# A change to a kernel

A Trainium2 kernel in raw Bass. Each change is traced through the code before it is run; then its result is given, and at the end why.

## The inputs

From the reference program:

~~~python
kernel_name = 'mk_decoder_postln_d1_seqx_r4_68b6b9'
~~~

The reference program's inputs, by name, type and shape:

~~~text
x: float32 [16, 112, 256]
ctx_1024: float32 [16, 375, 256]
L0_attn_ln0_w: float32 [256]
L0_attn_ln0_b: float32 [256]
L0_attn_ln1_w: float32 [4, 256]
L0_attn_ln1_b: float32 [4, 256]
L0_attn_ln2_w: float32 [4, 256]
L0_attn_ln2_b: float32 [4, 256]
L0_attn_time_decay: float32 [4, 256]
L0_attn_time_first: float32 [4, 256]
L0_attn_tmk: float32 [4, 256]
L0_attn_tmv: float32 [4, 256]
L0_attn_tmr: float32 [4, 256]
L0_attn_Wk: float32 [4, 256, 256]
L0_attn_Wv: float32 [4, 256, 256]
L0_attn_Wr: float32 [4, 256, 256]
L0_attn_Wo: float32 [4, 256, 256]
L0_attn_cmk: float32 [4, 256]
L0_attn_cmr: float32 [4, 256]
L0_attn_Wck: float32 [4, 1024, 256]
L0_attn_Wcv: float32 [4, 256, 1024]
L0_attn_Wcr: float32 [4, 256, 256]
L0_xattn_Wq: float32 [256, 256]
L0_xattn_bq: float32 [256]
L0_xattn_Wk: float32 [256, 256]
L0_xattn_bk: float32 [256]
L0_xattn_Wv: float32 [256, 256]
L0_xattn_bv: float32 [256]
L0_xattn_Wp: float32 [256, 256]
L0_xattn_bp: float32 [256]
L0_ffn_w_router: float32 [256, 8]
L0_ffn_w_gating: float32 [256, 8]
L0_ffn_w_gate: float32 [8, 256, 1024]
L0_ffn_w_up: float32 [8, 256, 1024]
L0_ffn_w_down: float32 [8, 1024, 256]
~~~

## The kernel

This version passes the check below. Parts that the changes do not touch are left out, as marked.

~~~python
from contextlib import ExitStack
import concourse.bass as bass
from concourse import mybir
from concourse.alu_op_type import AluOpType as ALU
FP32 = mybir.dt.float32
F32R = mybir.dt.float32r
ACT = mybir.ActivationFunctionType
AX = mybir.AxisListType
P = 128
B, T, C = 16, 112, 256
L, F = 4, 1024
CB = C // P
G = 4
GROUPS = B // G
STEPS = L * GROUPS
# ... lines 16 to 21 stand in the diff
PRM = {n: i for i, n in enumerate(NAMES)}
NPRM = len(NAMES)
S = 375
STILES = 3
ST = S // STILES
CG = 2
H, D = 16, 16
E = 8
FB = F // P // 2
WH = 2 * CB * FB * P + FB * C
GATE_TEMP = 0.1
N = B * T
TILES = N // P
# ... lines 35 to 38 left out
def route(pe, out, g, tiles):
    for i, k in enumerate(tiles):
# ... lines 41 to 50 left out
def load_half(engine, raw, io, e, h, loaded):
    f = slice(h * FB * P, (h + 1) * FB * P)
    for j, name in enumerate(("w_gate", "w_up")):
# ... lines 54 to 61 left out
def rwkv_phase(nc, g, io):
    ctx = ExitStack()
    with ctx:
        def sb(name, shape, dt=FP32):
            return ctx.enter_context(nc.sbuf_tensor(name, shape, dt))
        def sem(name):
            return ctx.enter_context(nc.semaphore(name))
        x = g["x"]
        ident = g["ident"]
        wk, wv, wr, wo, wcr = (sb(n, [P, CB, C]) for n in ("wk", "wv", "wr", "wo", "wcr"))
        stage = g["stage"]
        wckh, wckl = sb("wckh", [P, CB * F], F32R), sb("wckl", [P, CB * F], F32R)
        wcvh, wcvl = sb("wcvh", [P, SPLIT * C], F32R), sb("wcvl", [P, SPLIT * C], F32R)
        wcv = sb("wcv", [P, (F // P - SPLIT) * C])
        prm = sb("prm", [P, L, CB, NPRM])
# ... lines 77 to 84 stand in the diff
        rstd = {k: sb(f"rstd{k}", [T, G]) for k in (0, 1, 2)}
        shift = sb("shift", [T, G])
        h = {1: sb("h1", [P, CB, G, T1]), 2: sb("h2", [P, CB, G, T1])}
        diff = sb("diff", [P, CB, G, T])
        mixed = {n: sb("mix_" + n, [P, CB, G, T]) for n in ("k", "v", "r", "ck", "cr")}
        kp = sb("kp", [P, CB, G, T1])
        v = sb("v", [P, CB, G, T])
        th = sb("th", [P, CB, G, T])
        pp = sb("pp", [P, CB, G, T1])
        reset = sb("reset", [P, G, T1])
# ... lines 95 to 101 stand in the diff
        bb = sb("bb", [P, CB, G, T1])
        ckh, ckl = sb("ckh", [P, CB, G * T], F32R), sb("ckl", [P, CB, G * T], F32R)
        kf = [sb(f"kf{i}", [P, 2, G * T]) for i in range(4)]
        kfh, kfl = sb("kfh", [P, SPLIT, G * T], F32R), sb("kfl", [P, SPLIT, G * T], F32R)
        cth = sb("cth", [T, G, C])
        pair = [ctx.enter_context(nc.psum_tensor(f"pair{i}", [P, 2, 512], FP32)) for i in range(4)]
        params_in = sem("params_in")
        x_in = [sem(f"x_in{c}") for c in range(GROUPS)]
        wexp_done, w_ready = sem("wexp_done"), sem("w_ready")
        w_in = {n: sem("w_in_" + n) for n in ("k", "v", "r", "o", "cr", "cv")}
        stage_in, whi_ready, wlo_ready = sem("stage_in"), sem("whi_ready"), sem("wlo_ready")
        const_set = sem("const_set")
        lnstat = {k: sem(f"lnstat{k}") for k in (0, 1, 2)}
        lnlog = {k: sem(f"lnlog{k}") for k in (0, 1, 2)}
        lny0 = {k: sem(f"lny0{k}") for k in (0, 1, 2)}
        xn_ready = {k: sem(f"xn_ready{k}") for k in (1, 2)}
        turned = {k: sem(f"turned{k}") for k in (1, 2)}
        h_ready = {k: sem(f"h_ready{k}") for k in (1, 2)}
        shift_ready = sem("shift_ready")
# ... lines 121 to 127 stand in the diff
        ck_done, relu_done, square_done = sem("ck_done"), sem("relu_done"), sem("square_done")
        kfh_ready, kfl_ready = sem("kfh_ready"), sem("kfl_ready")
        cr_done, cth_ready = sem("cr_done"), sem("cth_ready")
        cv_done, cq_done, x_done = sem("cv_done"), sem("cq_done"), sem("x_done")
        dve_step = sem("dve_step")
        KVR = (1, 2, 0)
        HIDDEN = (1, 0, 2, 1)
        def valid(m):
            return 0 <= m < STEPS
        block = ctx.enter_context(nc.Block())
        @block.gpsimd
        def _(pool):
            for t in (h[1], h[2], e1b, e2b, aa):
                pool.memset(t[:, :, :, 0:1], 0.0).then_inc(const_set, 1)
            pool.memset(kp[:, :, :, 0:1], NEVER).then_inc(const_set, 1)
            pool.memset(eps[:], EPS).then_inc(const_set, 1)
            pool.memset(reset[:], 0.0).then_inc(const_set, 1)
            pool.memset(ident[:], 0.0).then_inc(const_set, 1)
            pool.wait_ge(const_set, 9)
            pool.memset(reset[:, :, 0:1], 2 * NEVER).then_inc(const_set, 1)
            pool.affine_select(out=ident[:], in_=ident[:], compare_op=ALU.not_equal, fill=1.0, base=0,
                               pattern=[[-1, P]], channel_multiplier=1).then_inc(const_set, 1)
        @block.sync
        def _(sp):
            xv = io["x"].rearrange("b t c -> t b c")
            for c in range(GROUPS):
                sp.dma_start(x[:, c * G:(c + 1) * G, :], xv[:, c * G:(c + 1) * G, :]).then_inc(x_in[c], 16)
                if c == 0:
                    sp.dma_start(ln0w[:], io["ln0_w"].partition_broadcast(T)).then_inc(params_in, 16)
                    sp.dma_start(ln0b[:], io["ln0_b"].partition_broadcast(T)).then_inc(params_in, 16)
                    sp.dma_start(prm[:, :, :, 0:NPRM - 1], io["prm"]).then_inc(params_in, 16)
            uses = (("k", wk, kvr_done, 3), ("v", wv, kvr_done, 3), ("r", wr, kvr_done, 3), ("o", wo, wo_done, 1),
                    ("cr", wcr, cr_done, 1), ("cv", wcv, cv_done, 2))
            def load_stage(l, name):
# ... lines 162 to 166 left out
                if name == "cv":
                    w = w[:, 0:SPLIT * C]
# ... lines 169 to 184 left out
        def _(dve):
            steps = [0]
            def did(ins):
                ins.then_inc(dve_step, 1)
                steps[0] += 1
                return steps[0]
            def after(n):
                dve.wait_ge(dve_step, n)
            def chunk(m):
                c = m % GROUPS
                return x[:, c * G:(c + 1) * G, :]
# ... lines 196 to 218 stand in the diff
                if done is not None:
# ... lines 220 to 226 stand in the diff
                dve.wait_ge(x_in[m], 16)
                stats(0, xc)
# ... lines 229 to 235 stand in the diff
                n = 0
                if m:
# ... lines 238 to 243 stand in the diff
                return n
            def mix(k, m, names, params, done, n):
                after(n)
                for name, mu in zip(names, params):
                    for b in range(CB):
                        dve.scalar_tensor_tensor(mixed[name][:, b], diff[:, b], param(m, b, mu),
                                                 h[k][:, b, :, 0:T], ALU.mult, ALU.add).then_inc(done, 1)
            def flat(t):
                return t[:].rearrange("p b g t -> p (b g t)")
            def at(t, first):
                return t[:, :, :, first:first + T].rearrange("p b g t -> p (b g) t")
            def tokens(t):
                return t[:].rearrange("p b g t -> p (b g) t")
            def wkv_arguments(m):
                n = 0
                if m % GROUPS == 0:
                    for b in range(CB):
                        n = did(dve.tensor_scalar(decay[:, b], reset[:], param(m, b, "w"), None, ALU.add))
                    after(n)
                dve.wait_ge(k_out, m + 1)
                n = did(dve.tensor_tensor_scan(flat(pp), flat(decay), flat(kp), 0.0, ALU.add, ALU.max))
                du = rw[m % 2]
# ... lines 266 to 274 stand in the diff
                dve.wait_ge(v_out, m + 1)
                n = did(dve.tensor_tensor(at(aa, 1), at(e2b, 1), tokens(v), ALU.mult))
                after(n)
# ... lines 278 to 308 stand in the diff
                return did(dve.tensor_tensor(xc.rearrange("p (i g) c -> p i (g c)", i=2),
                                             xc.rearrange("p (i g) c -> p i (g c)", i=2), pair[0][0:T], ALU.add))
            def low_ck(m):
                dve.wait_ge(ckh_ready, m + 1)
                dve.tensor_tensor(ckl[:], mixed["ck"][:].rearrange("p b g t -> p b (g t)"), ckh[:], ALU.subtract)\
                    .then_inc(ckl_ready, 1)
            def low_kf(m, j):
                dve.wait_ge(kfh_ready, SPLIT // 2 * m + j + 1)
                dve.tensor_tensor(kfl[:, 2 * j:2 * j + 2], kf[j][:], kfh[:, 2 * j:2 * j + 2], ALU.subtract)\
                    .then_inc(kfl_ready, 1)
            def low_weights(n, tile, high, used, count):
                dve.wait_ge(whi_ready, n + 1)
                if count:
                    dve.wait_ge(used, count)
                dve.tensor_tensor(tile[:], stage[:, 0:tile.shape[1]], high[:], ALU.subtract).then_inc(wlo_ready, 1)
            def gate_channel(m):
                for i in range(2):
# ... lines 326 to 329 left out
                    dve.scalar_tensor_tensor(cth[:, g2], cth[:, g2], 1.0,
                                             pair[3][0:T, i].rearrange("p (g c) -> p g c", c=C),
                                             ALU.add, ALU.mult).then_inc(cq_done, 1)
            def add_channel(m):
                xc = chunk(m)
                for i in range(2):
                    g2 = slice(2 * i, 2 * i + 2)
                    dve.wait_ge(cq_done, 2 * m + i + 1)
                    dve.scalar_tensor_tensor(xc[:, g2], cth[:, g2], 0.5, xc[:, g2], ALU.mult, ALU.add)\
                        .then_inc(x_done, 1)
            dve.wait_ge(const_set, 11)
# ... lines 341 to 347 stand in the diff
                    after(add_wkv(s))
                    stats(2, chunk(s))
                    if s % GROUPS == 0:
                        l = s // GROUPS
# ... lines 352 to 360 left out
                if valid(s):
                    n = difference(2, s)
                    mix(2, s, ("cr",), ("cmr",), mix2_ready, n)
                if valid(s - 1):
                    gate_channel(s - 1)
                if valid(s):
                    mix(2, s, ("ck",), ("cmk",), mix2_ready, n)
# ... lines 368 to 396 left out
        @block.scalar
        def _(act):
            def param(m, b, name):
                return prm[:, m // GROUPS, b, PRM[name]:PRM[name] + 1]
# ... lines 401 to 408 stand in the diff
                for b in range(CB):
                    act.wait_ge(turned[k], CB * m + b + 1)
                    act.activation(h[k][:, b, :, 1:T1], padded(banks[:, b, 0:G * T]), ACT.Identity,
                                   bias=param(m, b, b_), scale=param(m, b, w)).then_inc(h_ready[k], 1)
            def normalise1(m):
                act.wait_ge(shift_ready, m + 1)
                xc = x[:, (m % GROUPS) * G:(m % GROUPS + 1) * G, :]
                for i in range(G):
                    ins = act.activation(xn[1][:, i, :], xc[:, i, :], ACT.Identity, bias=shift[:, i:i + 1],
                                         scale=rstd[1][:, i:i + 1])
                ins.then_inc(xn_ready[1], 1)
            def out(m, which, dst, done, func=ACT.Copy, scale=1.0):
                act.wait_ge(kvr_done, 3 * m + which + 1)
                act.activation(dst, pair[KVR[which]][:, :, 0:G * T].rearrange("p b (g t) -> p b g t", t=T), func,
                               scale=scale).then_inc(done, 1)
            def high_ck(m):
                act.wait_ge(mix2_ready, 4 * m + 4)
                act.activation(ckh[:], mixed["ck"][:].rearrange("p b g t -> p b (g t)"), ACT.Copy).then_inc(ckh_ready, 1)
            def hidden(m, j):
# ... lines 428 to 434 left out
                act.activation(t[:], pair[HIDDEN[j]][:, :, 0:G * T], ACT.Relu).then_inc(relu_done, 1)
# ... lines 436 to 442 left out
                act.activation(kfh[:, 2 * j:2 * j + 2], t[:], ACT.Copy).then_inc(kfh_ready, 1)
            def high_weights(n, tile, used, count):
                act.wait_ge(stage_in, 16 * (n + 1))
                if count:
# ... lines 447 to 454 stand in the diff
                            .then_inc(exp_ready, 1)
# ... lines 456 to 474 stand in the diff
                    act.wait_ge(x_done, 2 * m)
                act.activation(cth[:], pair[3][0:T].rearrange("p i (g c) -> p (i g) c", c=C), ACT.Tanh,
                               scale=0.5).then_inc(cth_ready, 1)
            act.wait_ge(const_set, 11)
            act.wait_ge(params_in, 48)
# ... lines 480 to 486 stand in the diff
                    l = s // GROUPS
                    high_weights(2 * l, wckh, ck_done, 4 * GROUPS * l)
                if valid(s + 1):
# ... lines 490 to 496 left out
                if valid(s + 2):
                    norm_out(1, s + 2, pair[2], "ln1w", "ln1b")
                if valid(s):
                    norm_out(2, s, pair[0], "ln2w", "ln2b")
                if s < 0:
                    rsqrt0(1, s + 3)
                if valid(s + 2):
                    out(s + 2, 0, kp[:, :, :, 1:T1], k_out)
# ... lines 505 to 530 left out
                if s + 4 < GROUPS:
                    rsqrt0(0, s + 4)
                if valid(s):
                    hidden(s, 2)
                    hidden(s, 3)
        @block.tensor
        def _(pe):
            pe.wait_ge(const_set, 11)
            def turn(k, m, banks):
                pe.wait_ge(xn_ready[k], m + 1)
                for b in range(CB):
                    for i in range(G):
                        ins = pe.transpose(banks[:, b, i * T:(i + 1) * T], xn[k][:, i, b * P:(b + 1) * P],
                                           ident[0:T, 0:T])
                    ins.then_inc(turned[k], 1)
            def project(m, which, w, src, name):
                pe.wait_ge(w_in[name], 16 * (m // GROUPS + 1))
                for o in range(CB):
                    for b in range(CB):
                        if o == 0:
                            pe.wait_ge(mix1_ready, 6 * m + CB * which + b + 1)
# ... lines 552 to 561 stand in the diff
                return ins
            def hidden(m, j):
                banks = pair[HIDDEN[j]]
                for i in range(2):
                    n = 0
                    o = (2 * j + i) * P
                    for w, a in ((wckh, ckh), (wckl, ckh), (wckh, ckl)):
                        if i == 0 and j == 0 and a is ckl:
                            pe.wait_ge(ckl_ready, m + 1)
                        for b in range(CB):
                            ins = pe.matmul(banks[:, i, 0:G * T], w[:, b * F + o:b * F + o + P], a[:, b, :],
# ... lines 573 to 575 left out
            def channel_out(m, sequences):
                for i in sequences:
                    n = 0
                    for j in range(F // P):
# ... lines 580 to 583 left out
                        if j < SPLIT:
                            parts = [(a[:, j], w[:, j * C:(j + 1) * C]) for a, w in ((kfh, wcvh), (kfh, wcvl), (kfl, wcvh))]
                        else:
                            parts = [(kf[j // 2][:, j % 2], wcv[:, (j - SPLIT) * C:(j - SPLIT + 1) * C])]
                        for a, w in parts:
                            ins = pe.matmul(pair[3][0:T, i // 2, (i % 2) * C:(i % 2 + 1) * C], a[:, i * T:(i + 1) * T],
# ... lines 590 to 593 left out
            for s in range(-3, STEPS + 1):
                m = s
                if valid(m):
                    pe.wait_ge(w_in["o"], 16 * (m // GROUPS + 1))
                    if m:
# ... lines 599 to 605 stand in the diff
                    pe.wait_ge(w_in["cv"], 16 * (m // GROUPS + 1))
                    pe.wait_ge(cth_ready, m + 1)
                    channel_out(m, (0, 1, 2))
                m = s + 2
                if valid(m):
                    if m and s < 1:
                        pe.wait_ge(v_out, m)
                    turn(1, m, pair[2])
# ... lines 614 to 617 left out
                if valid(m):
                    turn(2, m, pair[0])
                m = s + 2
                if valid(m):
                    if m == 1:
                        pe.wait_ge(k_out, 1)
                    project(m, 0, wk, mixed["k"], "k")
                    project(m, 1, wv, mixed["v"], "v")
                    if m >= 2:
                        pe.wait_ge(h_ready[2], CB * (s + 1))
                    elif m:
                        pe.wait_ge(th_ready, 1)
                    project(m, 2, wr, mixed["r"], "r")
                m = s
                if valid(m):
# ... lines 633 to 639 stand in the diff
                        pe.wait_ge(k_out, m + 3)
                    hidden(m, 0)
                    if valid(m + 2):
                        pe.wait_ge(th_ready, m + 3)
# ... lines 644 to 649 left out
def attention_phase(nc, g, io):
    ctx = ExitStack()
    with ctx:
        def sb(name, shape, dt=FP32):
            return ctx.enter_context(nc.sbuf_tensor(name, shape, dt))
        def sem(name):
            return ctx.enter_context(nc.semaphore(name))
        x, ident = g["x"], g["ident"]
        wkv, bk, bv = g["wkv"], sb("bk", [ST, C]), sb("bv", [P, C])
# ... lines 659 to 661 left out
        k = [sb(f"k{i}", [ST, STILES, C]) for i in range(2)]
        v = [sb(f"v{i}", [ST, STILES, CB, P + 1]) for i in range(2)]
        top, total, rec = (sb(n, [ST, STILES * H]) for n in ("top", "total", "rec"))
# ... lines 665 to 667 left out
        wq, wp = sb("wq", [P, CB, C]), sb("wp", [P, CB, C])
        bq, bp = sb("bq", [T, C]), sb("bp", [T, C])
        eps = sb("eps3", [P, 1])
        xin = [sb(f"xin{i}", [T, G, C]) for i in range(2)]
        st, mv = ({i: sb(f"{n}{i}", [T, G, w]) for i in (1, 2)} for n, w in (("ast", 6), ("amv", 2)))
        lnv, y0, yy, rstd = ({i: sb(f"{n}{i}", [T, G]) for i in (1, 2)} for n in ("alnv", "ay0", "ayy", "arstd"))
        xt = sb("xt", [P, CB, G * T])
        q = sb("q", [T, G, C])
        qtop, qtotal, qrec = (sb(n, [T, G * H]) for n in ("qtop", "qtotal", "qrec"))
        qt = [sb(f"qt{i}", [P, CB, G * T]) for i in range(2)]
        den, lnden, rden = (sb(n, [P, CB, G * T]) for n in ("den", "alnden", "rden"))
        ot = sb("ot", [P, CB, G * T])
        pj = sb("pj", [T, G, C])
# ... lines 681 to 685 left out
        const_set, mask_set, bvm_ready = sem("aconst_set"), sem("mask_set"), sem("bvm_ready")
        proj_done, kv_done = sem("proj_done"), sem("kv_done")
        v_ready, arg_ready, exp_ready, k_ready = sem("v_ready"), sem("karg_ready"), sem("kexp_ready"), sem("k_ready")
# ... lines 689 to 692 left out
        lnstat, lnlog, lny0 = ({i: sem(f"{n}{i}") for i in (1, 2)} for n in ("alnstat", "alnlog", "alny0"))
# ... lines 694 to 706 left out
        def _(pool):
            pool.memset(eps[:], EPS).then_inc(const_set, 1)
            pool.memset(mask[:], 1.0).then_inc(mask_set, 1)
            for i in range(2):
                pool.memset(v[i][:, :, :, P:P + 1], 1.0).then_inc(const_set, 1)
# ... lines 712 to 746 left out
        def _(dve):
            steps = [0]
            def did(ins):
                ins.then_inc(dve_step, 1)
                steps[0] += 1
                return steps[0]
            def after(n):
                dve.wait_ge(dve_step, n)
            def chunk(c):
                return x[:, c * G:(c + 1) * G, :]
            def tiles(banks):
                return banks[0:T].rearrange("p i (g c) -> p (i g) c", c=C)
            def over_tokens(t):
                return t[:].unsqueeze(1).broadcast_to([T, G, C])
            def heads(t):
                return t[:].rearrange("p t (h d) -> p (t h) d", d=D)
            def spread(t):
                return t[:].unsqueeze(2).broadcast_to([t.shape[0], t.shape[1], D])
            def block_diagonals(s):
# ... lines 766 to 772 left out
                n = did(dve.tensor_tensor(kvm[:], ps[:, :, 0:P], mask[:].unsqueeze(1).broadcast_to([P, CB, P]), ALU.mult))
# ... lines 774 to 776 left out
                for b in range(CB):
                    dve.scalar_tensor_tensor(kvbd[:, o, b, :], bvm[:, b, :], kc[:, b:b + 1], kvm[:, b, :],
                                             ALU.mult, ALU.add).then_inc(bd_ready, 1)
            def k_arguments(s):
# ... lines 781 to 786 left out
                dve.tensor_tensor(ks[:], proj[0:ST, :, 0:C], bk[:].unsqueeze(1).broadcast_to([ST, STILES, C]),
                                  ALU.add).then_inc(kbias_done, 1)
                dve.wait_ge(kbias_done, s + 1)
                after(did(dve.tensor_reduce(top[:], heads(ks), AX.X, ALU.max)))
                dve.tensor_tensor(heads(ks), heads(ks), spread(top), ALU.subtract).then_inc(arg_ready, 1)
            def k_normalise(s):
                ks = k[s % 2]
                dve.wait_ge(exp_ready, s + 1)
                after(did(dve.tensor_reduce(total[:], heads(ks), AX.X, ALU.add)))
                after(did(dve.reciprocal(rec[:], total[:])))
                dve.tensor_tensor(heads(ks), heads(ks), spread(rec), ALU.mult).then_inc(k_ready, 1)
            def stats(i, c):
                xc = chunk(c)
                for j in range(G):
                    n = did(dve.bn_stats(st[i][:, j, :], xc[:, j, :]))
                after(n)
                for j in range(G):
                    last = dve.bn_aggr(mv[i][:, j, :], st[i][:, j, :])
                    if j < G - 1:
                        did(last)
                last.then_inc(lnstat[i], 1)
            def normalise(i, c, done):
                xc = chunk(c)
                dve.wait_ge(lny0[i], c + 1)
                after(did(dve.tensor_tensor(yy[i][:], y0[i][:], y0[i][:], ALU.mult)))
                after(did(dve.scalar_tensor_tensor(yy[i][:], mv[i][:, :, 1], EPS, yy[i][:], ALU.add, ALU.mult)))
                after(did(dve.tensor_scalar(yy[i][:], yy[i][:], -0.5, 1.5, ALU.mult, ALU.add)))
                after(did(dve.tensor_tensor(rstd[i][:], yy[i][:], y0[i][:], ALU.mult)))
                for j in range(G):
                    last = dve.tensor_scalar(xc[:, j, :], xc[:, j, :], mv[i][:, j, 0:1], rstd[i][:, j:j + 1],
                                             ALU.subtract, ALU.mult)
                    if j < G - 1:
                        did(last)
                last.then_inc(done, 1)
            def add_input(c):
                dve.wait_ge(xin_in[c % 2], 16 * (c // 2 + 1))
                dve.tensor_tensor(chunk(c), chunk(c), xin[c % 2][:], ALU.add).then_inc(sum_done, 1)
                dve.wait_ge(sum_done, c + 1)
                stats(1, c)
            def q_arguments(c):
# ... lines 827 to 829 left out
                dve.tensor_tensor(q[:], tiles(qbanks), over_tokens(bq), ALU.add).then_inc(qbias_done, 1)
                dve.wait_ge(qbias_done, c + 1)
                after(did(dve.tensor_reduce(qtop[:], heads(q), AX.X, ALU.max)))
                dve.tensor_tensor(heads(q), heads(q), spread(qtop), ALU.subtract).then_inc(qarg_ready, 1)
            def q_normalise(c):
                dve.wait_ge(qexp_ready, c + 1)
                after(did(dve.tensor_reduce(qtotal[:], heads(q), AX.X, ALU.add)))
                after(did(dve.reciprocal(qrec[:], qtotal[:])))
                dve.tensor_tensor(heads(q), heads(q), spread(qrec), ALU.mult).then_inc(q_ready, 1)
            def attend(c):
                dve.wait_ge(rden_ready, c + 1)
                after(did(dve.tensor_tensor(den[:], den[:], rden[:], ALU.mult)))
                after(did(dve.scalar_tensor_tensor(den[:], den[:], 2.0, rden[:], ALU.subtract, ALU.mult)))
# ... lines 843 to 846 left out
                dve.tensor_tensor(ot[:], qt[c % 2][:], den[:], ALU.subtract).then_inc(ot_ready, 1)
            def add_attention(c):
                dve.wait_ge(pj_done, c + 1)
                dve.tensor_tensor(pj[:], tiles(abanks), over_tokens(bp), ALU.add).then_inc(pj_read, 1)
                dve.wait_ge(pj_read, c + 1)
                after(did(dve.tensor_tensor(chunk(c), chunk(c), pj[:], ALU.add)))
                stats(2, c)
            def split_x2(c):
# ... lines 855 to 857 left out
                dve.tensor_tensor(g["xl"][:, :, cols], g["x2t"][:, :, cols], g["xh"][:, :, cols], ALU.subtract)\
                    .then_inc(g["xl_ready"], 1)
            def low_weights(j):
                dve.wait_ge(g["wh_ready"], j + 1)
                dve.tensor_tensor(part(g["wl"][0], j), part(g["raw"][0], j), part(g["wh"][0], j), ALU.subtract)\
# ... lines 863 to 865 left out
            dve.tensor_tensor(bvm[:], bv[:].rearrange("p (b c) -> p b c", b=CB),
                              mask[:].unsqueeze(1).broadcast_to([P, CB, P]), ALU.mult).then_inc(bvm_ready, 1)
# ... lines 868 to 895 left out
        def _(act):
            def v_out(s):
# ... lines 898 to 900 left out
                act.activation(v[s % 2][:, :, :, 0:P], proj[0:ST, :, C:2 * C].rearrange("p t (b c) -> p t b c", b=CB),
# ... lines 902 to 907 left out
            def rsqrt0(i, c):
                act.wait_ge(lnstat[i], c + 1)
                act.activation(lnv[i][:], mv[i][:, :, 1], ACT.Ln, bias=eps[0:T, :]).then_inc(lnlog[i], 1)
                act.wait_ge(lnlog[i], c + 1)
                act.activation(y0[i][:], lnv[i][:], ACT.Exp, scale=-0.5).then_inc(lny0[i], 1)
            def denominator_out(c):
# ... lines 914 to 916 left out
                act.activation(lnden[:], abanks[:, :, 0:G * T], ACT.Ln).then_inc(den_read, 1)
                act.activation(den[:], abanks[:, :, 0:G * T], ACT.Copy).then_inc(den_read, 1)
                act.wait_ge(den_read, 2 * c + 1)
                act.activation(rden[:], lnden[:], ACT.Exp, scale=-1.0).then_inc(rden_ready, 1)
# ... lines 921 to 929 left out
            act.wait_ge(const_set, 3)
            v_out(0)
            for n in range(SLOTS):
# ... lines 933 to 935 left out
                if n < B:
                    act.wait_ge(arg_ready, n + 1)
                    act.activation(k[n % 2][:], k[n % 2][:], ACT.Exp).then_inc(exp_ready, 1)
# ... lines 939 to 947 left out
                if i == 1 and c1 is not None:
                    act.wait_ge(qarg_ready, c1 + 1)
                    act.activation(q[:], q[:], ACT.Exp).then_inc(qexp_ready, 1)
# ... lines 951 to 961 left out
        def _(pe):
# ... lines 963 to 975 left out
            def turn(src, done):
                for b in range(CB):
                    for i in range(G):
                        ins = pe.transpose(qbanks[:, b, i * T:(i + 1) * T], src[:, i, b * P:(b + 1) * P], ident[0:T, 0:T])
                    ins.then_inc(done, 1)
            def tokens_out(banks, src, w, done):
                for i in range(G):
                    for b in range(CB):
                        ins = pe.matmul(banks[0:T, i // 2, (i % 2) * C:(i % 2 + 1) * C], src[:, b, i * T:(i + 1) * T],
                                        w[:, b, :], start=b == 0, stop=b == CB - 1)
                ins.then_inc(done, 1)
# ... lines 987 to 995 left out
            for n in range(SLOTS):
                i, c1, c2 = stage(n)
                if i == 1 and c1 is not None:
                    pe.wait_ge(xt_ready, c1 + 1)
                    tokens_out(qbanks, xt, wq, q_done)
# ... lines 1001 to 1003 left out
                if i == 2 and c2 is not None:
                    pe.wait_ge(ot_ready, c2 + 1)
                    tokens_out(abanks, ot, wp, pj_done)
# ... lines 1007 to 1043 left out
def expert_phase(nc, g, io):
    ctx = ExitStack()
    with ctx:
        def sb(name, shape, dt=FP32):
            return ctx.enter_context(nc.sbuf_tensor(name, shape, dt))
        def sem(name):
            return ctx.enter_context(nc.semaphore(name))
        x, ident, raw, raw_in, x2_kept = g["x"], g["ident"], g["raw"], g["raw_in"], g["x2_kept"]
        eps = sb("eps4", [P, 1])
        xh, xl, xt, logit, acc = g["xh"], g["xl"], g["x2t"], g["logit"], g["acc"]
        top, total, rec = (sb(n, [P, 2 * TILES]) for n in ("ltop", "ltotal", "lrec"))
# ... lines 1055 to 1061 left out
        xk = sb("xk", [P, TILES, C])
        st, mv = sb("fst", [P, TILES, 6]), sb("fmv", [P, TILES, 2])
        lnv, y0, yy, rstd, shift = (sb(n, [P, TILES]) for n in ("flnv", "fy0", "fyy", "frstd", "fshift"))
# ... lines 1065 to 1074 left out
        lnstat, lnlog, lny0, shift_ready, out_ready, out_stored = (sem(n) for n in (
# ... lines 1076 to 1090 left out
        def reached(engine, semaphore, count):
            if not isinstance(count, int) or count > 0:
                engine.wait_ge(semaphore, count)
# ... lines 1094 to 1102 left out
        def _(pool):
            pool.memset(eps[:], EPS).then_inc(eps_set, 1)
# ... lines 1105 to 1121 left out
        def _(dve):
            steps = [0]
            def did(ins):
                ins.then_inc(dve_step, 1)
                steps[0] += 1
                return steps[0]
            def after(n):
                dve.wait_ge(dve_step, n)
            def split_x(c):
# ... lines 1131 to 1133 left out
                dve.tensor_tensor(xl[:, :, cols], xt[:, :, cols], xh[:, :, cols], ALU.subtract).then_inc(xl_ready, 1)
            def low_weights(e, h, j):
                reached(dve, wh_ready, e * SPLIT_E + 3 * h + j + 1)
                reached(dve, down_done, e * DOWN_E + downs(h * GROUPS - GROUPS))
                dve.tensor_tensor(part(wl[h], j), part(raw[h], j), part(wh[h], j), ALU.subtract).then_inc(wl_ready, 1)
            def combine_weights():
# ... lines 1140 to 1144 left out
                dve.tensor_tensor(lf, lf, top[:].unsqueeze(2).broadcast_to([P, 2 * TILES, E]), ALU.subtract)\
                    .then_inc(larg_ready, 1)
                dve.wait_ge(lexp_ready, 1)
                after(did(dve.tensor_reduce(total[:], lf, AX.X, ALU.add)))
                after(did(dve.reciprocal(rec[:], total[:])))
                after(did(dve.tensor_tensor(lf, lf, rec[:].unsqueeze(2).broadcast_to([P, 2 * TILES, E]), ALU.mult)))
                after(did(dve.tensor_tensor(ct, logit[:, 0], logit[:, 1], ALU.mult)))
                after(did(dve.tensor_reduce(cws[:], ct, AX.X, ALU.add)))
                after(did(dve.tensor_scalar(cws[:], cws[:], 1e-9, None, ALU.add)))
                after(did(dve.reciprocal(cwr[:], cws[:])))
                dve.tensor_tensor(ct, ct, cwr[:].unsqueeze(2).broadcast_to([P, TILES, E]), ALU.mult)\
# ... lines 1156 to 1165 left out
            def low_h(e, n):
# ... lines 1167 to 1169 left out
                dve.tensor_tensor(hl[t % 2][:, f, 0:w], hf[f % 2][:, 0:w], hh[t % 2][:, f, 0:w], ALU.subtract)\
                    .then_inc(hl_ready, 1)
            def accumulate(e, t, start):
                for i, k in enumerate(tiles(t % GROUPS)):
                    if i % 2 == 0:
                        dve.wait_ge(down_done, e * DOWN_E + downs(t) + i // 2 + 1)
                    ps = bank[4 + 2 * (t % 2) + i // 2][:, (i % 2) * C:(i % 2 + 1) * C]
# ... lines 1177 to 1180 left out
                    else:
                        if i == 0:
                            dve.wait_ge(acc_done, e * ACC_E + accs(t - GROUPS + 1))
                        ins = dve.scalar_tensor_tensor(a, ps, w, a, ALU.mult, ALU.add)
# ... lines 1185 to 1199 left out
            def final_stats(c):
                k = tiles(c)
                xc = xk[:, k.start:k.stop, :]
                dve.wait_ge(xk_in, 16)
                dve.wait_ge(acc_done, (E - 1) * ACC_E + accs(STEPS_E - GROUPS + c) + len(k))
                after(did(dve.tensor_tensor(xc, xc, acc[:, k.start:k.stop, :], ALU.add)))
                for i in k:
                    last = did(dve.bn_stats(st[:, i, :], xk[:, i, :]))
                after(last)
                for i in k:
                    last = dve.bn_aggr(mv[:, i, :], st[:, i, :])
                    if i < k.stop - 1:
                        did(last)
                last.then_inc(lnstat, 1)
            def final_scale(c):
                k = slice(tiles(c).start, tiles(c).stop)
                dve.wait_ge(lny0, c + 1)
                after(did(dve.tensor_tensor(yy[:, k], y0[:, k], y0[:, k], ALU.mult)))
                after(did(dve.scalar_tensor_tensor(yy[:, k], mv[:, k, 1], EPS, yy[:, k], ALU.add, ALU.mult)))
                after(did(dve.tensor_scalar(yy[:, k], yy[:, k], -0.5, 1.5, ALU.mult, ALU.add)))
                after(did(dve.tensor_tensor(rstd[:, k], yy[:, k], y0[:, k], ALU.mult)))
                dve.scalar_tensor_tensor(shift[:, k], mv[:, k, 0], -1.0, rstd[:, k], ALU.mult, ALU.mult)\
# ... lines 1222 to 1236 left out
        def _(act):
# ... lines 1238 to 1269 left out
            act.activation(lf, lf, ACT.Exp).then_inc(lexp_ready, 1)
# ... lines 1271 to 1274 left out
            def rsqrt0(c):
                k = slice(tiles(c).start, tiles(c).stop)
                act.wait_ge(lnstat, c + 1)
                act.activation(lnv[:, k], mv[:, k, 1], ACT.Ln, bias=eps[:]).then_inc(lnlog, 1)
                act.wait_ge(lnlog, c + 1)
                act.activation(y0[:, k], lnv[:, k], ACT.Exp, scale=-0.5).then_inc(lny0, 1)
            def final_norm(c):
                act.wait_ge(shift_ready, c + 1)
                for k in tiles(c):
                    ins = act.activation(acc[:, k, :], xk[:, k, :], ACT.Identity, bias=shift[:, k:k + 1],
                                         scale=rstd[:, k:k + 1])
# ... lines 1286 to 1293 left out
        def _(pe):
# ... lines 1295 to 1312 left out
            def down(e, t):
                h = t // GROUPS % 2
                reached(pe, acc_done, e * ACC_E + accs(t - 1))
                for i, k in enumerate(tiles(t % GROUPS)):
                    n = 0
                    for f in range(FB):
                        if i == 0:
                            pe.wait_ge(hl_ready, e * HID_E + t * FB + f + 1)
                        for a, m in ((hh, wh), (hh, wl), (hl, wh)):
                            ins = pe.matmul(bank[4 + 2 * (t % 2) + i // 2][:, (i % 2) * C:(i % 2 + 1) * C],
                                            a[t % 2][:, f, i * P:(i + 1) * P],
                                            m[h][:, DOWN + f * C:DOWN + (f + 1) * C], start=n == 0,
# ... lines 1325 to 1342 left out
def build(nc, io):
    with ExitStack() as ctx:
        g = {
            "x": ctx.enter_context(nc.sbuf_tensor("x", [T, B, C], FP32)),
            "ident": ctx.enter_context(nc.sbuf_tensor("ident", [P, P], FP32)),
            "raw": [ctx.enter_context(nc.sbuf_tensor(f"raw{i}", [P, WH], FP32)) for i in range(2)],
            "ct_in": [ctx.enter_context(nc.semaphore(f"ct_in{i}")) for i in range(2)],
            "wkv_in": ctx.enter_context(nc.semaphore("wkv_in")),
            "raw_in": [ctx.enter_context(nc.semaphore(f"raw_in{i}")) for i in range(2)],
            "x2_kept": ctx.enter_context(nc.semaphore("x2_kept")),
# ... lines 1353 to 1358 left out
        g["wkv"] = g["raw"][1][:, cols:cols + CB * 2 * C].rearrange("p (b n) -> p b n", b=CB)
# ... lines 1360 to 1362 left out
        g["acc"] = ctx.enter_context(nc.sbuf_tensor("acc", [P, TILES, C], FP32))
# ... lines 1364 to 1368 left out
def lay_out(inputs):
# ... lines 1370 to 1375 left out
    for n, name in (("k", "Wk"), ("v", "Wv"), ("r", "Wr"), ("o", "Wo"), ("ck", "Wck"), ("cr", "Wcr"), ("cv", "Wcv")):
        out["w_" + n] = rows(np.swapaxes(a["attn_" + name], -1, -2))
    prm = [a["attn_" + n] for n in ("ln1_w", "ln1_b", "tmk", "tmv", "tmr", "time_decay", "time_first", "ln2_w",
                                    "ln2_b", "cmk", "cmr")]
    out["prm"] = np.ascontiguousarray(np.stack(prm).reshape(len(prm), L, CB, P).transpose(3, 1, 2, 0))
# ... lines 1381 to 1401 left out
~~~

## The check

Each version is built for the chip and then run in the instruction-level simulator with its race detector on. The run must end, and the outputs must be finite and agree with the reference within bounds. A version can fail by a data race, a semaphore race, a deadlock, NaN or inf, wrong values, a read of memory that it has not written, or a refusal by the build. The simulator fills memory that was never written with NaN and refuses most reads of bytes that still belong to an earlier tile.

## Change 1, to the kernel above

~~~diff
--- before.py
+++ after.py
@@ -16,6 +16,8 @@
 T1 = T + 1
 EPS = 1e-5
 NEVER = -1e38
+MOST = 2e17
+UNIT = -0.5 / C
 LN_EXP, EXP_TANH = "natural_log_exp_and_others", "exp_and_others"
 SPLIT = 2
 NAMES = ["ln1w", "ln1b", "tmk", "tmv", "tmr", "td", "u", "ln2w", "ln2b", "cmk", "cmr", "w"]
@@ -77,8 +79,10 @@
         ln0w, ln0b = sb("ln0w", [T, C]), sb("ln0b", [T, C])
         eps = sb("eps", [P, 1])
         xn = {1: sb("xn1", [T, G, C]), 2: sb("xn2", [T, G, C])}
-        st = {k: sb(f"st{k}", [T, G, 6]) for k in (0, 1, 2)}
-        mv = {k: sb(f"mv{k}", [T, G, 2]) for k in (0, 1, 2)}
+        st = {k: sb(f"st{k}", [T, G // 2, 6]) for k in (0, 1, 2)}
+        moments = {k: st[k][:].rearrange("p i (e n) -> p (i e) n", n=3) for k in (0, 1, 2)}
+        mean = {k: moments[k][:, :, 1] for k in (0, 1, 2)}
+        m2 = {k: moments[k][:, :, 2] for k in (0, 1, 2)}
         lnv = {k: sb(f"lnv{k}", [T, G]) for k in (0, 1, 2)}
         y0 = {k: sb(f"y0{k}", [T, G]) for k in (0, 1, 2)}
         yy = {k: sb(f"yy{k}", [T, G]) for k in (0, 1, 2)}
@@ -95,7 +99,7 @@
         decay = sb("decay", [P, CB, G, T1])
         dp, dk = sb("dp", [P, CB, G, T]), sb("dk", [P, CB, G, T])
         rw = [sb(f"rw{i}", [P, CB, G, T]) for i in range(2)]
-        e1, e2 = sb("e1", [P, CB, G, T]), sb("e2", [P, CB, G, T])
+        eu = sb("eu", [P, CB, G, T])
         e1b, e2b = sb("e1b", [P, CB, G, T1]), sb("e2b", [P, CB, G, T1])
         lnden, rec = e2b[:, :, :, 1:T1], e1b[:, :, :, 1:T1]
         aa = sb("aa", [P, CB, G, T1])
@@ -121,7 +125,7 @@
         mix1_ready, mix2_ready = sem("mix1_ready"), sem("mix2_ready")
         ckh_ready, ckl_ready = sem("ckh_ready"), sem("ckl_ready")
         kvr_done, k_out, v_out, th_ready = sem("kvr_done"), sem("k_out"), sem("v_out"), sem("th_ready")
-        arg_ready, side_ready, exp_ready = sem("arg_ready"), sem("side_ready"), sem("exp_ready")
+        arg_ready, exp_ready = sem("arg_ready"), sem("exp_ready")
         den_ready, num_ready, denlog, rec_ready = sem("den_ready"), sem("num_ready"), sem("denlog"), sem("rec_ready")
         wkv_ready = sem("wkv_ready")
         wo_done = sem("wo_done")
@@ -196,23 +200,17 @@
             def param(m, b, name):
                 return prm[:, m // GROUPS, b, PRM[name]:PRM[name] + 1]
             def stats(k, xc):
-                for i in range(G):
-                    n = did(dve.bn_stats(st[k][:, i, :], xc[:, i, :]))
-                after(n)
-                for i in range(G):
-                    last = dve.bn_aggr(mv[k][:, i, :], st[k][:, i, :])
-                    if i < G - 1:
-                        did(last)
-                last.then_inc(lnstat[k], 1)
+                for i in range(G // 2):
+                    dve.bn_stats(st[k][:, i, :], xc[:, 2 * i:2 * i + 2, :].rearrange("p g c -> p c g"))\
+                        .then_inc(lnstat[k], 1)
             def rsqrt(k, m):
                 dve.wait_ge(lny0[k], m + 1)
                 after(did(dve.tensor_tensor(yy[k][:], y0[k][:], y0[k][:], ALU.mult)))
-                after(did(dve.scalar_tensor_tensor(yy[k][:], mv[k][:, :, 1], EPS, yy[k][:], ALU.add, ALU.mult)))
-                after(did(dve.tensor_scalar(yy[k][:], yy[k][:], -0.5, 1.5, ALU.mult, ALU.add)))
-                after(did(dve.tensor_tensor(rstd[k][:], yy[k][:], y0[k][:], ALU.mult)))
+                after(did(dve.scalar_tensor_tensor(yy[k][:], m2[k], C * EPS, yy[k][:], ALU.add, ALU.mult)))
+                after(did(dve.scalar_tensor_tensor(rstd[k][:], yy[k][:], -3.0 * C, y0[k][:], ALU.add, ALU.mult)))
             def normalise(k, out, xc, done=None):
                 for i in range(G):
-                    last = dve.tensor_scalar(out[:, i, :], xc[:, i, :], mv[k][:, i, 0:1], rstd[k][:, i:i + 1],
+                    last = dve.tensor_scalar(out[:, i, :], xc[:, i, :], mean[k][:, i:i + 1], rstd[k][:, i:i + 1],
                                              ALU.subtract, ALU.mult)
                     if i < G - 1 or done is None:
                         n = did(last)
@@ -220,7 +218,7 @@
                     last.then_inc(done, 1)
                 return n
             def set_shift(m):
-                dve.scalar_tensor_tensor(shift[:], mv[1][:, :, 0], -1.0, rstd[1][:], ALU.mult, ALU.mult)\
+                dve.scalar_tensor_tensor(shift[:], mean[1], -1.0, rstd[1][:], ALU.mult, ALU.mult)\
                     .then_inc(shift_ready, 1)
             def first_norm(m):
                 xc = chunk(m)
@@ -229,7 +227,8 @@
                 rsqrt(0, m)
                 after(normalise(0, xc, xc))
                 dve.wait_ge(params_in, 48)
-                n = did(dve.tensor_tensor(xc, xc, ln0w[:].unsqueeze(1).broadcast_to([T, G, C]), ALU.mult))
+                n = did(dve.scalar_tensor_tensor(xc, xc, UNIT, ln0w[:].unsqueeze(1).broadcast_to([T, G, C]),
+                                                 ALU.mult, ALU.mult))
                 after(n)
                 after(did(dve.tensor_tensor(xc, xc, ln0b[:].unsqueeze(1).broadcast_to([T, G, C]), ALU.add)))
             def difference(k, m):
@@ -238,6 +237,9 @@
                     dve.wait_ge(*((kvr_done, 3 * m) if k == 1 else (cr_done, m)))
                 if k == 2:
                     dve.wait_ge(mix1_ready, 6 * min(m + 3, STEPS))
+                if k == 1:
+                    dve.wait_ge(h_ready[1], CB * (m + 1))
+                    return did(dve.tensor_tensor(tokens(diff), at(h[1], 1), at(h[1], 0), ALU.subtract))
                 for b in range(CB):
                     dve.wait_ge(h_ready[k], CB * m + b + 1)
                     n = did(dve.tensor_tensor(diff[:, b], h[k][:, b, :, 1:T1], h[k][:, b, :, 0:T], ALU.subtract))
@@ -266,9 +268,7 @@
                 after(n)
                 dve.tensor_tensor(tokens(dp), at(pp, 0), at(pp, 1), ALU.subtract).then_inc(arg_ready, 1)
                 dve.tensor_tensor(tokens(dk), at(kp, 1), at(pp, 1), ALU.subtract).then_inc(arg_ready, 1)
-                for b in range(CB):
-                    dve.scalar_tensor_tensor(du[:, b], kp[:, b, :, 1:T1], param(m, b, "u"),
-                                             pp[:, b, :, 0:T], ALU.add, ALU.subtract).then_inc(arg_ready, 1)
+                dve.tensor_tensor(tokens(du), at(kp, 1), at(pp, 0), ALU.subtract).then_inc(arg_ready, 1)
             def wkv_sums(m):
                 dve.wait_ge(exp_ready, 5 * m + 3)
                 did(dve.tensor_tensor_scan(flat(bb), flat(e1b), flat(e2b), 0.0, ALU.mult, ALU.add))
@@ -278,31 +278,22 @@
                 did(dve.tensor_tensor_scan(flat(aa), flat(e1b), flat(aa), 0.0, ALU.mult, ALU.add))
             def wkv_denominator(m):
                 dve.wait_ge(exp_ready, 5 * m + 5)
-                n = did(dve.tensor_tensor(tokens(dp), tokens(e1), at(bb, 0), ALU.mult))
-                after(n)
-                dve.tensor_tensor(dp[:], dp[:], e2[:], ALU.add).then_inc(den_ready, 1)
+                dve.scalar_tensor_tensor(tokens(dp), tokens(eu), MOST, at(bb, 0), ALU.min, ALU.add).then_inc(den_ready, 1)
             def wkv_numerator(m):
                 du = rw[m % 2]
-                n = did(dve.tensor_tensor(tokens(dk), tokens(e2), tokens(v), ALU.mult))
-                n = did(dve.tensor_tensor(tokens(du), tokens(e1), at(aa, 0), ALU.mult))
-                after(n)
-                n = did(dve.tensor_tensor(du[:], du[:], dk[:], ALU.add))
+                after(did(dve.scalar_tensor_tensor(tokens(dk), tokens(eu), MOST, tokens(v), ALU.min, ALU.mult)))
+                n = did(dve.tensor_tensor(tokens(du), tokens(dk), at(aa, 0), ALU.add))
                 dve.wait_ge(th_ready, m + 1)
                 after(n)
                 dve.scalar_tensor_tensor(du[:], th[:], 1.0, du[:], ALU.add, ALU.mult).then_inc(num_ready, 1)
             def wkv_out(m):
-                q = [0] * CB
-                for b in range(CB):
-                    dve.wait_ge(rec_ready, CB * m + b + 1)
-                    q[b] = did(dve.tensor_tensor(dk[:, b], dp[:, b], rec[:, b], ALU.mult))
-                for b in range(CB):
-                    after(q[b])
-                    q[b] = did(dve.scalar_tensor_tensor(dk[:, b], dk[:, b], 2.0, rec[:, b], ALU.subtract, ALU.mult))
+                dve.wait_ge(rec_ready, m + 1)
+                after(did(dve.tensor_tensor(tokens(dk), tokens(dp), at(e1b, 1), ALU.mult)))
+                n = did(dve.scalar_tensor_tensor(tokens(dk), tokens(dk), 2.0, at(e1b, 1), ALU.subtract, ALU.mult))
                 dve.wait_ge(num_ready, m + 1)
-                for b in range(CB):
-                    after(q[b])
-                    dve.scalar_tensor_tensor(rw[m % 2][:, b], rw[m % 2][:, b], -0.5, dk[:, b], ALU.mult, ALU.mult)\
-                        .then_inc(wkv_ready, 1)
+                after(n)
+                dve.scalar_tensor_tensor(tokens(rw[m % 2]), tokens(rw[m % 2]), -0.5, tokens(dk), ALU.mult, ALU.mult)\
+                    .then_inc(wkv_ready, 1)
             def add_wkv(m):
                 xc = chunk(m)
                 dve.wait_ge(wo_done, m + 1)
@@ -341,7 +332,10 @@
             dve.wait_ge(wexp_done, 1)
             pw = PRM["w"]
             dve.tensor_scalar(prm[:, :, :, pw:pw + 1], prm[:, :, :, pw:pw + 1], -1.0, None, ALU.mult).then_inc(w_ready, 1)
-            dve.wait_ge(w_ready, 1)
+            for name in ("ln1w", "ln2w"):
+                p = PRM[name]
+                dve.tensor_scalar(prm[:, :, :, p:p + 1], prm[:, :, :, p:p + 1], UNIT, None, ALU.mult).then_inc(w_ready, 1)
+            dve.wait_ge(w_ready, 3)
             first_norm(0)
             for s in range(-3, STEPS + 1):
                 if valid(s):
@@ -401,8 +395,8 @@
             def padded(t):
                 return t.rearrange("p (g t) -> p g t", t=T)
             def rsqrt0(k, m):
-                act.wait_ge(lnstat[k], m + 1)
-                act.activation(lnv[k][:], mv[k][:, :, 1], ACT.Ln, bias=eps[0:T, :]).then_inc(lnlog[k], 1)
+                act.wait_ge(lnstat[k], G // 2 * (m + 1))
+                act.activation(lnv[k][:], m2[k], ACT.Ln, bias=eps[0:T, :], scale=1.0 / C).then_inc(lnlog[k], 1)
                 act.wait_ge(lnlog[k], m + 1)
                 act.activation(y0[k][:], lnv[k][:], ACT.Exp, scale=-0.5).then_inc(lny0[k], 1)
             def norm_out(k, m, banks, w, b_):
@@ -447,8 +441,7 @@
                     act.wait_ge(used, count)
                 act.activation(tile[:], stage[:, 0:tile.shape[1]], ACT.Copy).then_inc(whi_ready, 1)
             def wkv_exp(m, what):
-                if what < 2:
-                    act.wait_ge(arg_ready, 4 * m + what + 1)
+                act.wait_ge(arg_ready, 3 * m + what + 1)
                 if what == 0:
                     for b in range(CB):
                         act.activation(e1b[:, b, :, 1:T1], dp[:, b], ACT.Exp, bias=param(m, b, "w"))\
@@ -456,19 +449,13 @@
                 elif what == 1:
                     act.activation(e2b[:, :, :, 1:T1], dk[:], ACT.Exp).then_inc(exp_ready, 1)
                 else:
-                    act.wait_ge(arg_ready, 4 * m + 4)
-                    for t, sign in ((e1, 1.0), (e2, -1.0)):
-                        act.activation(t[:], rw[m % 2][:], ACT.Relu, scale=sign).then_inc(side_ready, 1)
-                    for i, t in enumerate((e1, e2)):
-                        act.wait_ge(side_ready, 2 * m + i + 1)
-                        act.activation(t[:], t[:], ACT.Exp, scale=-1.0).then_inc(exp_ready, 1)
+                    for b in range(CB):
+                        act.activation(eu[:, b], rw[m % 2][:, b], ACT.Exp, bias=param(m, b, "u")).then_inc(exp_ready, 1)
             def reciprocal0(m):
                 act.wait_ge(den_ready, m + 1)
-                for b in range(CB):
-                    act.activation(lnden[:, b], dp[:, b], ACT.Ln).then_inc(denlog, 1)
-                for b in range(CB):
-                    act.wait_ge(denlog, CB * m + b + 1)
-                    act.activation(rec[:, b], lnden[:, b], ACT.Exp, scale=-1.0).then_inc(rec_ready, 1)
+                act.activation(lnden, dp[:], ACT.Ln).then_inc(denlog, 1)
+                act.wait_ge(denlog, m + 1)
+                act.activation(rec, lnden, ACT.Exp, scale=-1.0).then_inc(rec_ready, 1)
             def gate(m):
                 act.wait_ge(cr_done, m + 1)
                 if m:
@@ -480,7 +467,7 @@
             act.preload_act_table_set(LN_EXP)
             act.activation(prm[:, :, :, PRM["w"]:PRM["w"] + 1], prm[:, :, :, PRM["td"]:PRM["td"] + 1],
                            ACT.Exp).then_inc(wexp_done, 1)
-            act.wait_ge(w_ready, 1)
+            act.wait_ge(w_ready, 3)
             rsqrt0(0, 0)
             for s in range(-3, STEPS + 1):
                 if valid(s) and s % GROUPS == 0:
@@ -552,10 +539,10 @@
                         ins = pe.matmul(pair[KVR[which]][:, o, 0:G * T], w[:, b, o * P:(o + 1) * P],
                                         src[:, b].rearrange("p g t -> p (g t)"), start=b == 0, stop=b == CB - 1)
                 ins.then_inc(kvr_done, 1)
-            def tokens_out(banks, src, w, ready, count):
+            def tokens_out(banks, src, w, ready, count, waits):
                 for i in range(G):
                     for b in range(CB):
-                        if i == 0:
+                        if i == 0 and b < waits:
                             pe.wait_ge(ready, count + b + 1)
                         ins = pe.matmul(banks[0:T, i // 2, (i % 2) * C:(i % 2 + 1) * C], src[:, b, i, :], w[:, b, :],
                                         start=b == 0, stop=b == CB - 1)
@@ -599,7 +586,7 @@
                         pe.wait_ge(relu_done, 4 * m - 2)
                     else:
                         pe.wait_ge(th_ready, 2)
-                    tokens_out(pair[0], rw[m % 2], wo, wkv_ready, CB * m).then_inc(wo_done, 1)
+                    tokens_out(pair[0], rw[m % 2], wo, wkv_ready, m, 1).then_inc(wo_done, 1)
                 m = s - 1
                 if valid(m):
                     pe.wait_ge(wlo_ready, 2 * (m // GROUPS) + 2)
@@ -633,7 +620,7 @@
                     pe.wait_ge(w_in["cr"], 16 * (m // GROUPS + 1))
                     if m:
                         pe.wait_ge(cq_done, 2 * m)
-                    tokens_out(pair[3], mixed["cr"], wcr, mix2_ready, 4 * m).then_inc(cr_done, 1)
+                    tokens_out(pair[3], mixed["cr"], wcr, mix2_ready, 4 * m, CB).then_inc(cr_done, 1)
                     pe.wait_ge(wlo_ready, 2 * (m // GROUPS) + 1)
                     pe.wait_ge(ckh_ready, m + 1)
                     if valid(m + 2):
~~~

### Trace

1. The diff, in order.
 - Constants `MOST = 2e17`, `UNIT = -0.5 / C` are added.
 - `st` becomes [T, 2, 6]; `mv` gives way to the views `mean` and `m2`.
 - `e1`, `e2` are replaced by `eu`; `side_ready` is dropped.
 - `stats`: two `bn_stats` on interleaved token pairs, each incrementing `lnstat`.
 - `rsqrt`: one operation fewer; `normalise` and `set_shift` read `mean`.
 - `first_norm` multiplies by `UNIT`; `difference(1, ...)` becomes one instruction.
 - `wkv_arguments`: `du` without `u`, so three `arg_ready` per step.
 - `wkv_denominator`, `wkv_numerator`, `wkv_out`: new algebra, whole-tile instructions.
 - `ln1w`, `ln2w` are scaled by `UNIT`; `w_ready` reaches 3.
 - ACT: `rsqrt0`, `wkv_exp`, `reciprocal0` get new counts. PE: `tokens_out` takes `waits`.

2. Layout of the moments. The input `xc[:, 2 * i:2 * i + 2, :].rearrange("p g c -> p c g")` runs c0 of token 2i, c0 of token 2i+1, c1 of token 2i, and so on, 512 elements. If the six outputs are (count, mean, count times variance) for even then odd positions, the first three belong to token 2i and the last three to 2i+1. The view `"p i (e n) -> p (i e) n"` with n=3 gives row 2i+e, so `mean` is column 1 and `m2` column 2, both [T, 4] with stride 3. All 24 words per partition are written by the two calls. The Trainium skill does not say how this instruction lays out its outputs or treats a 3-D input; the layout is the one the old `bn_aggr` would merge.

3. Scale algebra. With v = var + EPS, `m2 + C*EPS` is C·v, so yy = C·v·y0². Then rstd = (yy − 3C)·y0 = −2C·y0·(1.5 − 0.5·v·y0²). `UNIT` is −1/(2C), which restores the true value. For k=0 it enters in `xc, UNIT, ln0w`; for k=1 and 2 through `ln1w` and `ln2w`, read as `scale=param(m, b, w)` in `norm_out`. The bias is not scaled. `set_shift` gives −mean·rstd with the same factor. ACT's guess is Ln(m2/C + eps), halved and negated. Values agree.

4. Who orders the parameter scaling? ACT waits `params_in` 48, writes column `w`, increments `wexp_done`; DVE waits for it, then scales three distinct columns. Both engines wait `w_ready` 3, and DVE is the only printed producer. Closed by `act.wait_ge(w_ready, 3)`.

5. Statistics counts. Step 0 gives `lnstat` 2, step 1 gives 4, step 15 gives 32; `rsqrt0` waits `G // 2 * (m + 1)`, equal each time. DVE's reads of `m2` and `mean` follow `lny0`, which follows the Ln that followed `lnstat`. Could the next `stats` overwrite `mean` under a reader? ACT's read of `m2` is over before DVE passes `lny0`; the remaining readers are earlier DVE instructions, and the Trainium skill's VectorE page says the next operation does not start until the pipe is empty, a gap that covers an earlier read though not a read after a write.

6. `difference(1, m)`: `h_ready[1]` reaches 2(m+1) after both `norm_out` instructions, so one wait covers both halves. `norm_out(1)` depends on `turned[1]`, not on anything between the two former halves. The result count goes through `did`, and `mix` does `after(n)`. No cycle appears.

7. WKV arguments. `arg_ready` runs 3m+1 for dp, 3m+2 for dk, 3m+3 for du; `wkv_exp` waits `3 * m + what + 1`. `exp_ready` adds 2 for `e1b`, 1 for `e2b`, 2 for `eu`: five per step. For m=0 the sums wait 3 and the denominator 5; for m=15, 78 and 80. Each matches.

8. WKV algebra. Formerly num/den = (e1·aa + e2·v)/(e1·bb + e2), with e2/e1 = exp(du). Now eu = exp(kp − pp + u), num = aa + eu·v, den = bb + eu; the quotient is unchanged. At t=0, pp is −1e38: the scan takes max(state − 2e38 + w, −1e38). So kp − pp is 1e38 and exp overflows to +inf. Does inf escape? Both readers apply `MOST, ..., ALU.min` first, so 2e17 is used. There bb and aa at position 0 are 0, from the zeroed first columns of `e1b`, `e2b`, `aa`. num is 2e17·v, den 2e17, quotient v. Nothing is inf after the clamp. The inf does stand in `eu` in every sequence; a simulator that refuses a non-finite intermediate would stop here, though the check names finite outputs. This is the chief doubt.

9. Read after write on `bb`: the denominator no longer waits on its own predecessor. In `wkv_sums` the `bb` scan is `did`, and later `after(n)` for the `aa` product waits for a count that includes it. Closed. The `aa` scan is not awaited there, but the denominator does not read `aa`; the numerator does, after `after(did(...tokens(dk)...))`, whose count includes the scan. Closed.

10. Does ACT overwrite `e1b` (as `rec`) while the `aa` scan reads it? The old denominator's `after(n)` covered the scan; it is gone. ACT's write follows `denlog`, following `den_ready`, attached to a DVE instruction after the scan. The Trainium skill's PSUM page calls the VectorE queue strict FIFO, and its VectorE page holds the next operation until the pipe empties, so the scan's reads precede the increment. `e2b`'s readers, the `bb` scan and the `aa` product, were awaited explicitly.

11. `reciprocal0`: `denlog` and `rec_ready` are now one per step, awaited at m+1 on both sides. ln(2e17) is about 39.8, exp(−39.8) about 5e-18, both normal. `wkv_out`: dk = d·r, then (dk − 2)·r after `after`, then −0.5·num·dk after `num_ready` and `after(n)`; that is 0.5·num·(2 − d·r)·r, with the 0.5 paired with tanh+1. One `wkv_ready` per step.

12. PE: `tokens_out(pair[0], ..., m, 1)` waits `wkv_ready` m+1 only at b=0; the single increment covers both halves. The `mix2_ready` call with `CB` waits 4m+1 and 4m+2 as before.

13. Reuse. `eu` is rewritten after `arg_ready` 3m+3, the same DVE position that guarded `e1` and `e2`. `dk` is overwritten by the numerator, whose input `eu` was made by ACT after its read of `dk`, provided the calls run in numbered order; the calling lines are left out. Storage shrinks: `e1` and `e2` become one tile, and `mv` goes.

14. Operand legality: `tokens(...)` and `at(...)` merge b and g with uniform strides, giving three dimensions. All two-input SBUF operands start at partition 0. The `mean` pointers are [T, 1] fp32.

15. Weighing. Counts, algebra and ordering agree in the printed lines. The riskiest new access is ACT's write of `rec` over `e1b`, closed by DVE order ahead of `den_ready`. The remaining risks are the overflow in `eu`, contained by `ALU.min` before any arithmetic, and the pair form of `bn_stats`. The forecast is a pass, with inf on the way as the main alternative.

Verdict before the run: it passes the check (chance of passing: 66 in 100).

### Result

The version produced NaN or inf.

~~~text
NonfiniteError: dt.float32@rw0_set:[[896, 128], [1, 448]]_acted has 525 nonfinite elements, 0.91552734375%
~~~

## Trying a fix

Step 8 found this. The message's `rw0` is the `Exp` input in `wkv_exp`, one half of 448 columns; 525 of 57344 results are 0.9155%. First tokens explain 128 × 4 = 512; the other 13 are likely large key jumps. The exponent needs a bound before `Exp`.

~~~diff
--- before.py
+++ after.py
@@ -269,5 +269,6 @@
                 dve.tensor_tensor(tokens(dp), at(pp, 0), at(pp, 1), ALU.subtract).then_inc(arg_ready, 1)
                 dve.tensor_tensor(tokens(dk), at(kp, 1), at(pp, 1), ALU.subtract).then_inc(arg_ready, 1)
-                dve.tensor_tensor(tokens(du), at(kp, 1), at(pp, 0), ALU.subtract).then_inc(arg_ready, 1)
+                after(did(dve.tensor_tensor(tokens(du), at(kp, 1), at(pp, 0), ALU.subtract)))
+                dve.tensor_scalar(tokens(du), tokens(du), 60.0, None, ALU.min).then_inc(arg_ready, 1)
             def wkv_sums(m):
                 dve.wait_ge(exp_ready, 5 * m + 3)
~~~

The bound covers first tokens and large jumps alike: exp(60 + u) stays finite for u below about 28, and `MOST` still caps the result. `arg_ready` stays at three per step, and `after(did(...))` orders the in-place read. No space is added. The remaining risks are a race on `e1b` between the `aa` scan and `rec`, and the paired `bn_stats`, which the stopped run may have hidden. Chance of passing: 80 in 100.

The patched version passed the check.

The run confirms that bounding `du` before the `Exp` removes the inf and that no further fault stops the check; it was not run on a chip. It does not locate the 13 extra elements. The patch keeps the `Exp` finite for `u` below about 28, since `u` is still added after the bound. It gives up the one-instruction `du`: DVE gains an instruction and a wait. Both readers of `eu` already cap it at `MOST`, so wherever the new bound acts and `u` is above about -20 they use 2e17 with or without the patch. The patch therefore quiets the check and does not change the values computed from `eu` there.

## Why change 1 failed

The rule comes from the message: an activation's own result must be finite, even on the way. `MOST` bounds only what DVE reads later. Before the change, `ACT.Relu` of both signs ahead of `ACT.Exp, scale=-1.0` kept every argument at or below 0.

On a chip `ALU.min` would bound +inf to 2e17 before use, so probably only the checker objects; the argument there is finite, about 1e38, and the Trainium skill's ScalarE page says that exp overflows for far positive inputs.

The trace in hindsight. Step 8 went wrong in how it weighed what it had found. It derived the inf, asked "Does inf escape?" and closed on `ALU.min`, a DVE operation that runs only after ACT has written `eu`. It named a refusal of a non-finite intermediate as its chief doubt, but set against it that "the check names finite outputs", although the check also lists "NaN or inf" as a failure of its own, apart from wrong values. It also looked only at first tokens. Step 15 then treated an overflow that occurs in every sequence as a mere alternative.

Steps 5 and 10 lean too hard on the pipe emptying between VectorE operations: the VectorE page adds that a next operation that is not held starts earlier. Neither point is the reported fault, and the patched version passed with that order as it was. Step 2 also miscounts: the new `st` is [T, 2, 6], so the two calls write 12 words per partition, not 24; this has no part in the fault.

To carry over. When a change drops a bound ahead of an Exp and clamps its result instead, evaluate the argument at sentinel values such as `NEVER`: in this check an inf written by the activation already fails, whatever clamps it later.
